# Layers 2 and 3 of the per-group epilogue rebuilt in feature-major form, with both normalising scales deferred to the layer-3 output

A Trainium2 kernel in raw Bass, reviewed for correctness before it was run.

## The reference

~~~python
import numpy as np
import jax
import jax.numpy as jnp
def _softmax(x, axis=-1):
    return jax.nn.softmax(x, axis=axis)
def _gelu(x):
    return jax.nn.gelu(x, approximate=True)
def _silu(x):
    return jax.nn.silu(x)
def _sigmoid(x):
    return jax.nn.sigmoid(x)
def _layernorm(x, axis=-1, eps=1e-05):
    m = jnp.mean(x, axis=axis, keepdims=True)
    v = jnp.var(x, axis=axis, keepdims=True)
    return (x - m) / jnp.sqrt(v + eps)
def _scatter_add(tgt, idx, src, axis=0):
    return tgt.at[idx].add(src)
def _segment_sum(src, seg, n):
    return jax.ops.segment_sum(src, seg, n)
kernel_name = 'mk_rec_standalone_d1_rec_r8_47949d'
def setup_inputs(seed: int=0):
    np.random.seed(seed)
    _w = jnp.asarray
    def _rec_inputs():
        import jax
        import jax.numpy as jnp
        _rk = jax.random.key(seed)
        r_x = jax.random.uniform(jax.random.fold_in(_rk, 1), (1024, 10240), jnp.float32, 0.0, 1)
        return r_x
    r_x = _rec_inputs()
    def _L0_rec_setup():
        import jax, jax.numpy as jnp
        import numpy as np
        F = 5120
        def leaky_relu(x):
            return jnp.maximum(0.05 * x, x)
        def layer_norm(x):
            mu = jnp.mean(x, axis=-1, keepdims=True)
            sigma = jnp.sqrt(jnp.mean((x - mu) ** 2, axis=-1, keepdims=True))
            return (x - mu) / sigma
        key = jax.random.key(seed)
        k_x, k1, k2, k3, k4 = jax.random.split(key, 5)
        B = 256
        x = jax.random.uniform(k_x, (B, 2 * F), dtype=jnp.float32)
        W1 = jax.random.normal(k1, (256, F), dtype=jnp.float32) * 0.01
        W2 = jax.random.normal(k2, (64, 256), dtype=jnp.float32) * 0.05
        W3 = jax.random.normal(k3, (8, 128), dtype=jnp.float32) * 0.1
        W4 = jax.random.normal(k4, (1, 8), dtype=jnp.float32) * 0.3
        return {'x': x, 'W1': W1, 'W2': W2, 'W3': W3, 'W4': W4}
    _L0_rec_all = _L0_rec_setup()
    _L0_rec_in = {k: v for k, v in _L0_rec_all.items() if k in ('W1', 'W2', 'W3', 'W4')}
    del _L0_rec_all
    return {'r_x': r_x, 'L0_rec_W1': _L0_rec_in['W1'], 'L0_rec_W2': _L0_rec_in['W2'], 'L0_rec_W3': _L0_rec_in['W3'], 'L0_rec_W4': _L0_rec_in['W4']}
def reference(r_x, L0_rec_W1, L0_rec_W2, L0_rec_W3, L0_rec_W4):
    import jax
    import jax.numpy as jnp
    def _L0_rec_ref(x, W1, W2, W3, W4):
        import jax, jax.numpy as jnp
        import numpy as np
        F = 5120
        def leaky_relu(x):
            return jnp.maximum(0.05 * x, x)
        def layer_norm(x):
            mu = jnp.mean(x, axis=-1, keepdims=True)
            sigma = jnp.sqrt(jnp.mean((x - mu) ** 2, axis=-1, keepdims=True))
            return (x - mu) / sigma
        x = x.reshape(-1, 2 * F)
        x1, x2 = (x[:, :F], x[:, F:])
        h1 = leaky_relu(layer_norm(x1 @ W1.T))
        h2 = leaky_relu(layer_norm(x2 @ W1.T))
        h1 = leaky_relu(layer_norm(h1 @ W2.T))
        h2 = leaky_relu(layer_norm(h2 @ W2.T))
        h = jnp.concatenate([h1, h2], axis=-1)
        h = leaky_relu(layer_norm(h @ W3.T))
        return h @ W4.T
    y = _L0_rec_ref(r_x, L0_rec_W1, L0_rec_W2, L0_rec_W3, L0_rec_W4)
    return y
_drawn_inputs = setup_inputs
def setup_inputs(seed=0):
    import zlib
    import numpy as np
    out = dict(_drawn_inputs(seed))
    spreads = {}
    factors = {}
    for name, (base, spread) in spreads.items():
        noise = np.random.default_rng([zlib.crc32(name.encode()), seed]).standard_normal(out[name].shape)
        drawn = base * np.exp(spread * noise) if base else spread * noise
        out[name] = jnp.asarray(drawn.astype(out[name].dtype))
    for name, factor in factors.items():
        out[name] = (out[name] * factor).astype(out[name].dtype)
    return out
~~~

## The kernel before

This version passed the check below.

~~~python
from contextlib import ExitStack
import concourse.bass as bass
from concourse import mybir
ALU = mybir.AluOpType
ACT = mybir.ActivationFunctionType
AX = mybir.AxisListType
F32 = mybir.dt.float32
F32R = mybir.dt.float32r
P = 128
F = 5120
N1, N2, N3 = 256, 64, 8
ROWS = 1024
CHUNKS = F // P
UC = 2
UNITS = CHUNKS // UC
RING = 4
ROUNDS = UNITS // RING
GR = 256
GROUPS = ROWS // GR
T = GR // P
GC = 2 * GR
TILES = ROWS // P
M = N1 // P
J = 2 * T
LEAK = 0.05
WARM_UP = 8
EPI = 12
def rec_kernel(nc, x, w1, w2, w3, w4, out):
    with ExitStack() as ctx:
        def sb(name, shape, dt=F32):
            return ctx.enter_context(nc.sbuf_tensor(name, shape, dt))
        def ps(name, shape):
            return ctx.enter_context(nc.psum_tensor(name, shape, F32))
        def sem(name):
            return ctx.enter_context(nc.semaphore(name))
        x_raw = sb("x_raw", [P, RING, UC * GC])
        x_hi = sb("x_hi", [P, RING, UC * GC], F32R)
        x_lo = sb("x_lo", [P, RING, UC * GC], F32R)
        w_raw = sb("w_raw", [P, UNITS, UC * N1])
        w_mean = sb("w_mean", [P, UNITS, UC])
        w_sum = sb("w_sum", [P, RING])
        unused = sb("unused", [P, N1])
        w_hi = sb("w_hi", [P, RING, UC * N1], F32R)
        w_lo = sb("w_lo", [P, RING, UC * N1], F32R)
        w2_sb = sb("w2_sb", [P, M, N2])
        w3_sb = sb("w3_sb", [P, 2 * N3])
        w2_mean = sb("w2_mean", [P, M])
        w3_mean = sb("w3_mean", [P, 2])
        w4_sb = sb("w4_sb", [P, T, N3])
        ident = sb("ident", [P, P])
        ones = sb("ones", [P, 1])
        zeros = sb("zeros", [P, GC], mybir.dt.bfloat16)
        h1_fm = sb("h1_fm", [P, M, GC])
        a1_fm = sb("a1_fm", [P, M, GC])
        sq1_fm = sb("sq1_fm", [P, M, GC])
        sq1_sum = sb("sq1_sum", [P, GC])
        h2 = sb("h2", [P, J, N2])
        a2 = sb("a2", [P, J, N2])
        a2_fm = sb("a2_fm", [P, T, P])
        sq2 = sb("sq2", [P, J, N2])
        h3 = sb("h3", [P, T, N3])
        a3 = sb("a3", [P, T, N3])
        weighted = sb("weighted", [P, T, N3])
        y_sum = sb("y_sum", [P, T])
        y = sb("y", [P, TILES])
        sq3 = sb("sq3", [P, T, N3])
        half3 = sb("half3", [P, T, N3])
        var = [sb(f"var{k}", [P, n]) for k, n in enumerate((J, J, T), 1)]
        inv = [sb(f"inv{k}", [P, n]) for k, n in enumerate((J, J, T), 1)]
        minus_half = sb("minus_half", [P, J])
        acc = ps("acc", [P, 2, M, GC])
        rows_ps = ps("rows_ps", [P, T, GC])
        feat_ps = ps("feat_ps", [P, T, GC])
        h2_ps = rows_ps[:, :, 0:2 * N2].rearrange("p t (h n) -> p t h n", h=2)
        h3_ps = rows_ps[:, :, 2 * N2:2 * N2 + 2 * N3].rearrange("p t (h n) -> p t h n", h=2)
        var1_ps = feat_ps[:, T - 1, P:P + J]
        a2_ps = feat_ps[:, :, 0:P]
        x_landed = [sem(f"x_landed{s}") for s in range(RING)]
        w_landed = [sem(f"w_landed{s}") for s in range(RING)]
        first_w_landed = sem("first_w_landed")
        first_x_landed = sem("first_x_landed")
        small_landed = sem("small_landed")
        w_mean_step = sem("w_mean_step")
        w23_centred = sem("w23_centred")
        zeros_ready = sem("zeros_ready")
        ident_zero = sem("ident_zero")
        ident_ready = sem("ident_ready")
        half_ready = sem("half_ready")
        ones_ready = sem("ones_ready")
        first_mean = sem("first_mean")
        first_sum = sem("first_sum")
        w_summed = sem("w_summed")
        mean_a_ready = sem("mean_a_ready")
        mean_b_ready = sem("mean_b_ready")
        first_hi = sem("first_hi")
        first_lo = sem("first_lo")
        hi_ready = sem("hi_ready")
        lo_ready = sem("lo_ready")
        multiplied = sem("multiplied")
        h1_copied = [sem(f"h1_copied{t}") for t in range(T)]
        a1_ready = sem("a1_ready")
        h1_squared = sem("h1_squared")
        sq1_summed = sem("sq1_summed")
        h2_summed = sem("h2_summed")
        h2_scaled = sem("h2_scaled")
        a2_ready = sem("a2_ready")
        a2_turned = sem("a2_turned")
        a2_copied = sem("a2_copied")
        h3_summed = sem("h3_summed")
        var1_summed = sem("var1_summed")
        var_ready = [sem(f"var{k}_ready") for k in (1, 2, 3)]
        inv_ready = [sem(f"inv{k}_ready") for k in (1, 2, 3)]
        y_ready = sem("y_ready")
        dve_step = sem("dve_step")
        y_stored = sem("y_stored")
        block = ctx.enter_context(nc.Block())
        @block.sync
        def _(sp):
            def load(g, r, s, first=False):
                u = r * RING + s
                if not first:
                    sp.wait_ge(lo_ready, g * UNITS + (r - 1) * RING + s + 1)
                if g is 0:
                    sp.dma_start(w_raw[:, bass.ds(u, 1), :],
                                 w1[bass.ds(u, 1)].rearrange("a p n -> p a n")).then_inc(w_landed[s], 16)
                sp.dma_start(x_raw[:, s, :],
                             x[g, bass.ds(u, 1)].rearrange("a p n -> p (a n)")).then_inc(x_landed[s], 16)
            sp.dma_start(w_raw[:, 0, 0:N1], w1[0, :, 0:N1]).then_inc(first_w_landed, 16)
            sp.dma_start(x_raw[:, 0, 0:GC], x[0, 0, :, 0:GC]).then_inc(first_x_landed, 16)
            sp.dma_start(w_raw[:, 0, N1:], w1[0, :, N1:]).then_inc(w_landed[0], 16)
            sp.dma_start(x_raw[:, 0, GC:], x[0, 0, :, GC:]).then_inc(x_landed[0], 16)
            for s in range(1, RING):
                load(0, 0, s, first=True)
            with sp.Fori(1, ROUNDS) as r:
                for s in range(RING):
                    load(0, r, s)
            sp.dma_start(w2_sb[:], w2).then_inc(small_landed, 16)
            sp.dma_start(w3_sb[:], w3).then_inc(small_landed, 16)
            sp.dma_start(w4_sb[:], w4.rearrange("(o t) n -> o t n", o=1).broadcast_to([P, T, N3]))\
                .then_inc(small_landed, 16)
            with sp.Fori(1, GROUPS) as g:
                with sp.Fori(0, ROUNDS) as r:
                    for s in range(RING):
                        load(g, r, s)
            sp.wait_ge(y_ready, GROUPS)
            sp.dma_start(out, y[:]).then_inc(y_stored, 16)
            sp.wait_ge(y_stored, 16)
        @block.gpsimd
        def _(pool):
            pool.memset(zeros[:], 0.0).then_inc(zeros_ready, 1)
            pool.memset(ident[:], 0.0).then_inc(ident_zero, 1)
            pool.memset(minus_half[:], -0.5).then_inc(half_ready, 1)
            pool.memset(ones[:], 1.0).then_inc(ones_ready, 1)
            pool.wait_ge(ident_zero, 1)
            pool.affine_select(out=ident[:], in_=ident[:], compare_op=ALU.not_equal, fill=1.0,
                               base=0, pattern=[[-1, P]], channel_multiplier=1).then_inc(ident_ready, 1)
            pool.wait_ge(half_ready, 1)
            def invert(e, layer):
                n = (J, J, T)[layer]
                pool.wait_ge(var_ready[layer], e + 1)
                pool.tensor_tensor(inv[layer][:], var[layer][:], minus_half[:, 0:n], ALU.pow)\
                    .then_inc(inv_ready[layer], 1)
            with pool.Fori(0, GROUPS) as e:
                for layer in range(3):
                    invert(e, layer)
        @block.scalar
        def _(act):
            def centre_w(u, s, c):
                return act.activation(w_hi[:, s, c * N1:(c + 1) * N1], w_raw[:, u, c * N1:(c + 1) * N1],
                                      ACT.Identity, bias=w_mean[:, u, c:c + 1], scale=1.0)
            def split_hi(g, r, s):
                u = r * RING + s
                if g is 0:
                    act.wait_ge(w_landed[s], 16 * (r + 1))
                    act.activation(unused[:], w_raw[:, u, N1:], ACT.Copy, scale=-1.0 / N1,
                                   accum_out=w_mean[:, u, 1:2]).then_inc(mean_b_ready, 1)
                act.wait_ge(x_landed[s], 16 * (g * ROUNDS + r + 1))
                if not (g is 0 and r is 0):
                    act.wait_ge(multiplied, g * UNITS + (r - 1) * RING + s + 1)
                act.copy(x_hi[:, s, :], x_raw[:, s, :])
                if g is 0:
                    act.wait_ge(mean_a_ready, u)
                    act.wait_ge(mean_b_ready, u)
                centre_w(u, s, 0)
                centre_w(u, s, 1).then_inc(hi_ready, 1)
            def copy_h1(e):
                act.wait_ge(multiplied, (e + 1) * UNITS)
                for t in range(T):
                    cols = slice(t * 2 * P, (t + 1) * 2 * P)
                    act.copy(h1_fm[:, 0, cols], acc[:, e % 2, 0, cols]).then_inc(h1_copied[t], 1)
            def square_h1(e):
                for t in range(T):
                    act.wait_ge(h1_copied[t], 2 * (e + 1))
                    cols = slice(t * 2 * P, (t + 1) * 2 * P)
                    act.activation(sq1_fm[:, :, cols], h1_fm[:, :, cols], ACT.Square, scale=N1 ** -0.5)\
                        .then_inc(h1_squared, 1)
            def scale_h2(e):
                act.wait_ge(inv_ready[0], e + 1)
                for t in range(T):
                    act.wait_ge(h2_summed, T * e + t + 1)
                    for h in range(2):
                        j = 2 * t + h
                        ins = act.activation(h2[:, j, :], h2_ps[:, t, h, :], ACT.Copy, scale=inv[0][:, j:j + 1])
                    ins.then_inc(h2_scaled, 1)
            def stages(e, n):
                if n == 2:
                    copy_h1(e)
                    square_h1(e)
                if n == 6:
                    scale_h2(e)
            act.wait_ge(first_mean, 1)
            centre_w(0, 0, 0)
            act.wait_ge(first_x_landed, 16)
            act.copy(x_hi[:, 0, 0:GC], x_raw[:, 0, 0:GC]).then_inc(first_hi, 1)
            act.wait_ge(first_mean, 2)
            centre_w(0, 0, 1)
            act.wait_ge(x_landed[0], 16)
            act.copy(x_hi[:, 0, GC:], x_raw[:, 0, GC:]).then_inc(hi_ready, 1)
            for s in range(1, RING):
                split_hi(0, 0, s)
            with act.Fori(1, ROUNDS) as r:
                for s in range(RING):
                    split_hi(0, r, s)
            with act.Fori(1, GROUPS) as g:
                for n in range(EPI):
                    split_hi(g, n // RING, n % RING)
                    stages(g - 1, n)
                with act.Fori(EPI // RING, ROUNDS) as r:
                    for s in range(RING):
                        split_hi(g, r, s)
            for n in range(EPI):
                stages(GROUPS - 1, n)
        @block.vector
        def _(dve):
            STEPS = 7
            taken = [0]
            def step(e, ins):
                taken[0] += 1
                ins.then_inc(dve_step, 1)
                dve.wait_ge(dve_step, STEPS * e + taken[0])
            def low_w(u, s, c):
                cols = slice(c * N1, (c + 1) * N1)
                return dve.scalar_tensor_tensor(out=w_lo[:, s, cols], in0=w_raw[:, u, cols],
                                                scalar=w_mean[:, u, c:c + 1], in1=w_hi[:, s, cols].bitcast(F32),
                                                op0=ALU.add, op1=ALU.subtract)
            def split_lo(g, r, s, next_unit=None):
                u = r * RING + s
                if next_unit:
                    r1, s1 = next_unit
                    u1 = r1 * RING + s1
                    dve.wait_ge(w_landed[s1], 16 * (r1 + 1))
                    dve.tensor_reduce(w_sum[:, s1:s1 + 1], w_raw[:, u1, 0:N1], AX.X, ALU.add).then_inc(w_summed, 1)
                dve.wait_ge(hi_ready, g * UNITS + u + 1)
                low_w(u, s, 0)
                low_w(u, s, 1)
                if next_unit:
                    dve.wait_ge(w_summed, u1)
                    dve.tensor_scalar(w_mean[:, u1, 0:1], w_sum[:, s1:s1 + 1], -1.0 / N1, None, ALU.mult)\
                        .then_inc(mean_a_ready, 1)
                dve.tensor_tensor(x_lo[:, s, :], x_raw[:, s, :], x_hi[:, s, :].bitcast(F32),
                                  ALU.subtract).then_inc(lo_ready, 1)
            def copy_h1(e):
                dve.wait_ge(multiplied, (e + 1) * UNITS)
                for t in range(T):
                    cols = slice(t * 2 * P, (t + 1) * 2 * P)
                    dve.tensor_copy(h1_fm[:, 1, cols], acc[:, e % 2, 1, cols]).then_inc(h1_copied[t], 1)
            def leaky(x):
                return dve.scalar_tensor_tensor(out=x, in0=x, scalar=LEAK, in1=x, op0=ALU.mult, op1=ALU.max)
            def leak1(e):
                for t in range(T):
                    dve.wait_ge(h1_copied[t], 2 * (e + 1))
                    cols = slice(t * 2 * P, (t + 1) * 2 * P)
                    h = h1_fm[:, :, cols]
                    dve.scalar_tensor_tensor(out=a1_fm[:, :, cols], in0=h, scalar=LEAK, in1=h,
                                             op0=ALU.mult, op1=ALU.max).then_inc(a1_ready, 1)
            def sum_squares1(e):
                for t in range(T):
                    dve.wait_ge(h1_squared, T * e + t + 1)
                    cols = slice(t * 2 * P, (t + 1) * 2 * P)
                    dve.tensor_tensor(sq1_sum[:, cols], sq1_fm[:, 0, cols], sq1_fm[:, 1, cols], ALU.add)\
                        .then_inc(sq1_summed, 1)
            def variance1(e):
                dve.wait_ge(var1_summed, e + 1)
                dve.tensor_copy(var[0][:], var1_ps).then_inc(var_ready[0], 1)
            def layer2(e):
                for t in range(T):
                    dve.wait_ge(h2_scaled, T * e + t + 1)
                    tile = slice(2 * t, 2 * t + 2)
                    dve.scalar_tensor_tensor(out=a2[:, tile, :], in0=h2[:, tile, :], scalar=LEAK,
                                             in1=h2[:, tile, :], op0=ALU.mult, op1=ALU.max).then_inc(a2_ready, 1)
                step(e, dve.scalar_tensor_tensor(out=sq2[:], in0=h2[:], scalar=1.0 / N2, in1=h2[:],
                                                 op0=ALU.mult, op1=ALU.mult))
                dve.tensor_reduce(var[1][:], sq2[:], AX.X, ALU.add).then_inc(var_ready[1], 1)
            def copy_a2(e):
                for t in range(T):
                    dve.wait_ge(a2_turned, T * e + t + 1)
                    dve.tensor_copy(a2_fm[:, t, :], a2_ps[:, t, :]).then_inc(a2_copied, 1)
            def layer3(e):
                dve.wait_ge(inv_ready[1], e + 1)
                for t in range(T):
                    dve.wait_ge(h3_summed, T * e + t + 1)
                    ins = dve.tensor_scalar(half3[:, t, :], h3_ps[:, t, 0, :], inv[1][:, 2 * t:2 * t + 1], None,
                                            ALU.mult)
                step(e, ins)
                for t in range(T):
                    ins = dve.scalar_tensor_tensor(out=h3[:, t, :], in0=h3_ps[:, t, 1, :],
                                                   scalar=inv[1][:, 2 * t + 1:2 * t + 2], in1=half3[:, t, :],
                                                   op0=ALU.mult, op1=ALU.add)
                step(e, ins)
                step(e, dve.scalar_tensor_tensor(out=sq3[:], in0=h3[:], scalar=1.0 / N3, in1=h3[:],
                                                 op0=ALU.mult, op1=ALU.mult))
                dve.tensor_reduce(var[2][:], sq3[:], AX.X, ALU.add).then_inc(var_ready[2], 1)
                step(e, dve.scalar_tensor_tensor(out=a3[:], in0=h3[:], scalar=LEAK, in1=h3[:],
                                                 op0=ALU.mult, op1=ALU.max))
                step(e, dve.tensor_tensor(weighted[:], a3[:], w4_sb[:], ALU.mult))
                step(e, dve.tensor_reduce(y_sum[:], weighted[:], AX.X, ALU.add))
                dve.wait_ge(inv_ready[2], e + 1)
                dve.tensor_tensor(y[:, bass.ds(e * T, T)], y_sum[:], inv[2][:], ALU.mult).then_inc(y_ready, 1)
            def stages(e, n):
                if n == 0:
                    taken[0] = 0
                if n == 2:
                    copy_h1(e)
                    leak1(e)
                    sum_squares1(e)
                if n == 5:
                    variance1(e)
                if n == 6:
                    layer2(e)
                if n == 7:
                    copy_a2(e)
                if n == 8:
                    layer3(e)
                    assert taken[0] == STEPS, taken[0]
            for c, landed in ((0, first_w_landed), (1, w_landed[0])):
                dve.wait_ge(landed, 16)
                dve.tensor_reduce(w_sum[:, c:c + 1], w_raw[:, 0, c * N1:(c + 1) * N1], AX.X, ALU.add)\
                    .then_inc(first_sum, 1)
                dve.wait_ge(first_sum, c + 1)
                dve.tensor_scalar(w_mean[:, 0, c:c + 1], w_sum[:, c:c + 1], -1.0 / N1, None, ALU.mult)\
                    .then_inc(first_mean, 1)
            dve.wait_ge(first_mean, 2)
            dve.wait_ge(first_hi, 1)
            low_w(0, 0, 0)
            dve.tensor_tensor(x_lo[:, 0, 0:GC], x_raw[:, 0, 0:GC], x_hi[:, 0, 0:GC].bitcast(F32),
                              ALU.subtract).then_inc(first_lo, 1)
            dve.wait_ge(w_landed[1], 16)
            dve.tensor_reduce(w_sum[:, 1:2], w_raw[:, 1, 0:N1], AX.X, ALU.add).then_inc(w_summed, 1)
            dve.wait_ge(hi_ready, 1)
            low_w(0, 0, 1)
            dve.wait_ge(w_summed, 1)
            dve.tensor_scalar(w_mean[:, 1, 0:1], w_sum[:, 1:2], -1.0 / N1, None, ALU.mult).then_inc(mean_a_ready, 1)
            dve.tensor_tensor(x_lo[:, 0, GC:], x_raw[:, 0, GC:], x_hi[:, 0, GC:].bitcast(F32),
                              ALU.subtract).then_inc(lo_ready, 1)
            for s in range(1, RING):
                split_lo(0, 0, s, ((s + 1) // RING, (s + 1) % RING))
            with dve.Fori(1, ROUNDS - 1) as r:
                for s in range(RING):
                    split_lo(0, r, s, (r + (s + 1) // RING, (s + 1) % RING))
            for s in range(RING):
                split_lo(0, ROUNDS - 1, s, (ROUNDS - 1, s + 1) if s + 1 < RING else None)
            dve.wait_ge(small_landed, 48)
            w3_blocks = w3_sb[:].rearrange("p (h n) -> p h n", h=2)
            dve.tensor_reduce(w2_mean[:], w2_sb[:], AX.X, ALU.add)
            dve.tensor_reduce(w3_mean[:], w3_blocks, AX.X, ALU.add).then_inc(w_mean_step, 1)
            dve.wait_ge(w_mean_step, 1)
            dve.tensor_scalar(w2_mean[:], w2_mean[:], 1.0 / N2, None, ALU.mult)
            dve.tensor_scalar(w3_mean[:], w3_mean[:], 1.0 / N3, None, ALU.mult).then_inc(w_mean_step, 1)
            dve.wait_ge(w_mean_step, 2)
            for k in range(2):
                dve.tensor_scalar(w2_sb[:, k, :], w2_sb[:, k, :], w2_mean[:, k:k + 1], None, ALU.subtract)
                ins = dve.tensor_scalar(w3_blocks[:, k, :], w3_blocks[:, k, :], w3_mean[:, k:k + 1], None,
                                        ALU.subtract)
            ins.then_inc(w23_centred, 1)
            with dve.Fori(1, GROUPS) as g:
                for n in range(EPI):
                    split_lo(g, n // RING, n % RING)
                    stages(g - 1, n)
                with dve.Fori(EPI // RING, ROUNDS) as r:
                    for s in range(RING):
                        split_lo(g, r, s)
            for n in range(EPI):
                stages(GROUPS - 1, n)
        @block.tensor
        def _(pe):
            def multiply(g, s, chunks, hi, lo, start=False):
                wh = w_hi[:, s, :].rearrange("p (c m n) -> p c m n", c=UC, m=M)
                wl = w_lo[:, s, :].rearrange("p (c m n) -> p c m n", c=UC, m=M)
                xh = x_hi[:, s, :].rearrange("p (c n) -> p c n", c=UC)
                xl = x_lo[:, s, :].rearrange("p (c n) -> p c n", c=UC)
                pe.wait_ge(*hi)
                for c in chunks:
                    for m in range(M):
                        pe.matmul(acc[:, g % 2, m, :], wh[:, c, m, :], xh[:, c, :],
                                  start=(start and c == 0), stop=False, skip_group_check=True)
                pe.wait_ge(*lo)
                for c in chunks:
                    for m in range(M):
                        pe.matmul(acc[:, g % 2, m, :], wh[:, c, m, :], xl[:, c, :],
                                  start=False, stop=False, skip_group_check=True)
                        ins = pe.matmul(acc[:, g % 2, m, :], wl[:, c, m, :], xh[:, c, :],
                                        start=False, stop=True, skip_group_check=True)
                return ins
            def unit(g, r, s, start=False):
                n = g * UNITS + r * RING + s + 1
                multiply(g, s, range(UC), (hi_ready, n), (lo_ready, n), start).then_inc(multiplied, 1)
            def layer2(e):
                for t in range(T):
                    pe.wait_ge(a1_ready, T * e + t + 1)
                    for h in range(2):
                        j = 2 * t + h
                        for m in range(M):
                            ins = pe.matmul(h2_ps[:, t, h, :], a1_fm[:, m, j * P:(j + 1) * P],
                                            w2_sb[:, m, :], start=(m == 0), stop=(m == M - 1))
                    ins.then_inc(h2_summed, 1)
            def sum_variance1(e):
                for t in range(T):
                    pe.wait_ge(sq1_summed, T * e + t + 1)
                    for j in range(2 * t, 2 * t + 2):
                        ins = pe.matmul(var1_ps[:, j:j + 1], sq1_sum[:, j * P:(j + 1) * P], ones[:],
                                        start=True, stop=True)
                ins.then_inc(var1_summed, 1)
            def turn_a2(e):
                for t in range(T):
                    pe.wait_ge(a2_ready, T * e + t + 1)
                    pe.transpose(a2_ps[:, t, :], a2[:, 2 * t:2 * t + 2, :].rearrange("p h n -> p (h n)"),
                                 ident[:]).then_inc(a2_turned, 1)
            def layer3(e):
                for t in range(T):
                    pe.wait_ge(a2_copied, T * e + t + 1)
                    pe.matmul(h3_ps[:, t].rearrange("p h n -> p (h n)"), a2_fm[:, t, :], w3_sb[:],
                              start=True, stop=True).then_inc(h3_summed, 1)
            def stages(e, n):
                if n == 1:
                    layer2(e)
                    sum_variance1(e)
                if n == 4:
                    turn_a2(e)
                if n == 5:
                    layer3(e)
            pe.wait_ge(zeros_ready, 1)
            for _ in range(WARM_UP):
                pe.matmul(feat_ps[:, 0, :], zeros[:, 0:P], zeros[:], start=True, stop=True)
            multiply(0, 0, [0], (first_hi, 1), (first_lo, 1), start=True)
            multiply(0, 0, [1], (hi_ready, 1), (lo_ready, 1)).then_inc(multiplied, 1)
            for s in range(1, RING):
                unit(0, 0, s)
            with pe.Fori(1, ROUNDS) as r:
                for s in range(RING):
                    unit(0, r, s)
            pe.wait_ge(ident_ready, 1)
            pe.wait_ge(ones_ready, 1)
            pe.wait_ge(w23_centred, 1)
            with pe.Fori(1, GROUPS) as g:
                for n in range(EPI):
                    unit(g, n // RING, n % RING, start=(n == 0))
                    stages(g - 1, n)
                with pe.Fori(EPI // RING, ROUNDS) as r:
                    for s in range(RING):
                        unit(g, r, s)
            for n in range(EPI):
                stages(GROUPS - 1, n)
def kernel(r_x, L0_rec_W1, L0_rec_W2, L0_rec_W3, L0_rec_W4):
    import numpy as np
    import concourse.bacc as bacc
    from concourse.bass_utils import run_bass_kernel_spmd
    x = np.asarray(r_x).reshape(P, GROUPS, T, 2, UNITS, UC, P)
    x = np.ascontiguousarray(x.transpose(1, 4, 6, 5, 2, 3, 0)).reshape(GROUPS, UNITS, P, UC * GC)
    w1 = np.asarray(L0_rec_W1).reshape(N1, UNITS, UC, P)
    w1 = np.ascontiguousarray(w1.transpose(1, 3, 2, 0)).reshape(UNITS, P, UC * N1)
    w2 = np.ascontiguousarray(np.asarray(L0_rec_W2).reshape(N2, M, P).transpose(2, 1, 0))
    w3 = np.zeros((2, N2, 2, N3), np.asarray(L0_rec_W3).dtype)
    for h in range(2):
        w3[h, :, h, :] = np.asarray(L0_rec_W3)[:, h * N2:(h + 1) * N2].T
    w3 = w3.reshape(P, 2 * N3)
    w4 = np.ascontiguousarray(np.concatenate([np.asarray(L0_rec_W4)] * T))
    nc = bacc.Bacc("TRN2", target_bir_lowering=False, num_devices=1)
    arrays = {"x": x, "w1": w1, "w2": w2, "w3": w3, "w4": w4}
    args = [nc.dram_tensor(n, a.shape, mybir.dt.from_np(a.dtype), kind="ExternalInput").ap() for n, a in arrays.items()]
    out = nc.dram_tensor("out", (P, TILES), F32, kind="ExternalOutput").ap()
    rec_kernel(nc, *args, out)
    r = run_bass_kernel_spmd(nc, [arrays], core_ids=[0])
    return np.asarray(r.results[0]["out"]).reshape(ROWS, 1)
~~~

## The change

The epilogue no longer scales layer 2 by the first inverse deviation and no longer transposes it on the tensor engine. Zero-padded W2 blocks act as the stationary operand, so layer 2 lands feature-major with both halves stacked on 128 partitions, ready to be layer 3's stationary operand. A positive scale commutes with the leaky activation, so both inverse deviations are applied to the 16 layer-3 columns. The second variance comes from a matmul of the squares against a two-column selector, divided by the first variance.

~~~diff
--- before.py
+++ after.py
@@ -41,51 +41,52 @@
         w_sum = sb("w_sum", [P, RING])
         unused = sb("unused", [P, N1])
         w_hi = sb("w_hi", [P, RING, UC * N1], F32R)
         w_lo = sb("w_lo", [P, RING, UC * N1], F32R)
-        w2_sb = sb("w2_sb", [P, M, N2])
+        w2_raw = sb("w2_raw", [P, M, N2])
+        w2_sb = sb("w2_sb", [P, 2, M, 2 * N2])
         w3_sb = sb("w3_sb", [P, 2 * N3])
         w2_mean = sb("w2_mean", [P, M])
         w3_mean = sb("w3_mean", [P, 2])
         w4_sb = sb("w4_sb", [P, T, N3])
-        ident = sb("ident", [P, P])
         ones = sb("ones", [P, 1])
+        half_ones = sb("half_ones", [P, 2])
         zeros = sb("zeros", [P, GC], mybir.dt.bfloat16)
         h1_fm = sb("h1_fm", [P, M, GC])
         a1_fm = sb("a1_fm", [P, M, GC])
         sq1_fm = sb("sq1_fm", [P, M, GC])
         sq1_sum = sb("sq1_sum", [P, GC])
-        h2 = sb("h2", [P, J, N2])
-        a2 = sb("a2", [P, J, N2])
+        h2_fm = sb("h2_fm", [P, T, P])
         a2_fm = sb("a2_fm", [P, T, P])
-        sq2 = sb("sq2", [P, J, N2])
+        sq2_fm = sb("sq2_fm", [P, T, P])
+        part3 = sb("part3", [P, T, 2, N3])
+        half3 = sb("half3", [P, T, 2, N3])
         h3 = sb("h3", [P, T, N3])
         a3 = sb("a3", [P, T, N3])
         weighted = sb("weighted", [P, T, N3])
         y_sum = sb("y_sum", [P, T])
         y = sb("y", [P, TILES])
         sq3 = sb("sq3", [P, T, N3])
-        half3 = sb("half3", [P, T, N3])
         var = [sb(f"var{k}", [P, n]) for k, n in enumerate((J, J, T), 1)]
         inv = [sb(f"inv{k}", [P, n]) for k, n in enumerate((J, J, T), 1)]
+        var1_inverse = sb("var1_inverse", [P, J])
         minus_half = sb("minus_half", [P, J])
         acc = ps("acc", [P, 2, M, GC])
-        rows_ps = ps("rows_ps", [P, T, GC])
-        feat_ps = ps("feat_ps", [P, T, GC])
-        h2_ps = rows_ps[:, :, 0:2 * N2].rearrange("p t (h n) -> p t h n", h=2)
-        h3_ps = rows_ps[:, :, 2 * N2:2 * N2 + 2 * N3].rearrange("p t (h n) -> p t h n", h=2)
-        var1_ps = feat_ps[:, T - 1, P:P + J]
-        a2_ps = feat_ps[:, :, 0:P]
+        h2_ps = ps("h2_ps", [P, T, GC])
+        h3_bank = ps("h3_bank", [P, GC])
+        var_bank = ps("var_bank", [P, GC])
+        h3_ps = h3_bank[:, 0:T * 2 * N3].rearrange("p (t h n) -> p t h n", t=T, h=2)
+        var1_ps = var_bank[:, 0:J]
+        var2_ps = var_bank[:, J:2 * J]
         x_landed = [sem(f"x_landed{s}") for s in range(RING)]
         w_landed = [sem(f"w_landed{s}") for s in range(RING)]
         first_w_landed = sem("first_w_landed")
         first_x_landed = sem("first_x_landed")
         small_landed = sem("small_landed")
         w_mean_step = sem("w_mean_step")
         w23_centred = sem("w23_centred")
         zeros_ready = sem("zeros_ready")
-        ident_zero = sem("ident_zero")
-        ident_ready = sem("ident_ready")
+        w2_zeroed = sem("w2_zeroed")
         half_ready = sem("half_ready")
         ones_ready = sem("ones_ready")
         first_mean = sem("first_mean")
         first_sum = sem("first_sum")
@@ -101,14 +102,15 @@
         a1_ready = sem("a1_ready")
         h1_squared = sem("h1_squared")
         sq1_summed = sem("sq1_summed")
         h2_summed = sem("h2_summed")
-        h2_scaled = sem("h2_scaled")
+        h2_copied = sem("h2_copied")
+        h2_squared = sem("h2_squared")
         a2_ready = sem("a2_ready")
-        a2_turned = sem("a2_turned")
-        a2_copied = sem("a2_copied")
         h3_summed = sem("h3_summed")
         var1_summed = sem("var1_summed")
+        var1_inverted = sem("var1_inverted")
+        var2_summed = sem("var2_summed")
         var_ready = [sem(f"var{k}_ready") for k in (1, 2, 3)]
         inv_ready = [sem(f"inv{k}_ready") for k in (1, 2, 3)]
         y_ready = sem("y_ready")
         dve_step = sem("dve_step")
@@ -133,9 +135,9 @@
                 load(0, 0, s, first=True)
             with sp.Fori(1, ROUNDS) as r:
                 for s in range(RING):
                     load(0, r, s)
-            sp.dma_start(w2_sb[:], w2).then_inc(small_landed, 16)
+            sp.dma_start(w2_raw[:], w2).then_inc(small_landed, 16)
             sp.dma_start(w3_sb[:], w3).then_inc(small_landed, 16)
             sp.dma_start(w4_sb[:], w4.rearrange("(o t) n -> o t n", o=1).broadcast_to([P, T, N3]))\
                 .then_inc(small_landed, 16)
             with sp.Fori(1, GROUPS) as g:
@@ -147,15 +149,16 @@
             sp.wait_ge(y_stored, 16)
         @block.gpsimd
         def _(pool):
             pool.memset(zeros[:], 0.0).then_inc(zeros_ready, 1)
-            pool.memset(ident[:], 0.0).then_inc(ident_zero, 1)
+            pool.memset(w2_sb[:], 0.0).then_inc(w2_zeroed, 1)
             pool.memset(minus_half[:], -0.5).then_inc(half_ready, 1)
+            pool.memset(half_ones[:], 0.0).then_inc(half_ready, 1)
             pool.memset(ones[:], 1.0).then_inc(ones_ready, 1)
-            pool.wait_ge(ident_zero, 1)
-            pool.affine_select(out=ident[:], in_=ident[:], compare_op=ALU.not_equal, fill=1.0,
-                               base=0, pattern=[[-1, P]], channel_multiplier=1).then_inc(ident_ready, 1)
-            pool.wait_ge(half_ready, 1)
+            pool.wait_ge(half_ready, 2)
+            for h in range(2):
+                pool.wait_ge(ones_ready, h + 1)
+                pool.memset(half_ones[h * N2:(h + 1) * N2, h:h + 1], 1.0).then_inc(ones_ready, 1)
             def invert(e, layer):
                 n = (J, J, T)[layer]
                 pool.wait_ge(var_ready[layer], e + 1)
                 pool.tensor_tensor(inv[layer][:], var[layer][:], minus_half[:, 0:n], ALU.pow)\
@@ -193,22 +196,20 @@
                     act.wait_ge(h1_copied[t], 2 * (e + 1))
                     cols = slice(t * 2 * P, (t + 1) * 2 * P)
                     act.activation(sq1_fm[:, :, cols], h1_fm[:, :, cols], ACT.Square, scale=N1 ** -0.5)\
                         .then_inc(h1_squared, 1)
-            def scale_h2(e):
-                act.wait_ge(inv_ready[0], e + 1)
+            def copy_h2(e):
                 for t in range(T):
                     act.wait_ge(h2_summed, T * e + t + 1)
-                    for h in range(2):
-                        j = 2 * t + h
-                        ins = act.activation(h2[:, j, :], h2_ps[:, t, h, :], ACT.Copy, scale=inv[0][:, j:j + 1])
-                    ins.then_inc(h2_scaled, 1)
+                    act.copy(h2_fm[:, t, :], h2_ps[:, t, 0:P]).then_inc(h2_copied, 1)
+                    act.activation(sq2_fm[:, t, :], h2_ps[:, t, 0:P], ACT.Square, scale=N2 ** -0.5)\
+                        .then_inc(h2_squared, 1)
             def stages(e, n):
                 if n == 2:
                     copy_h1(e)
                     square_h1(e)
-                if n == 6:
-                    scale_h2(e)
+                if n == 3:
+                    copy_h2(e)
             act.wait_ge(first_mean, 1)
             centre_w(0, 0, 0)
             act.wait_ge(first_x_landed, 16)
             act.copy(x_hi[:, 0, 0:GC], x_raw[:, 0, 0:GC]).then_inc(first_hi, 1)
@@ -281,33 +282,28 @@
                         .then_inc(sq1_summed, 1)
             def variance1(e):
                 dve.wait_ge(var1_summed, e + 1)
                 dve.tensor_copy(var[0][:], var1_ps).then_inc(var_ready[0], 1)
-            def layer2(e):
-                for t in range(T):
-                    dve.wait_ge(h2_scaled, T * e + t + 1)
-                    tile = slice(2 * t, 2 * t + 2)
-                    dve.scalar_tensor_tensor(out=a2[:, tile, :], in0=h2[:, tile, :], scalar=LEAK,
-                                             in1=h2[:, tile, :], op0=ALU.mult, op1=ALU.max).then_inc(a2_ready, 1)
-                step(e, dve.scalar_tensor_tensor(out=sq2[:], in0=h2[:], scalar=1.0 / N2, in1=h2[:],
-                                                 op0=ALU.mult, op1=ALU.mult))
-                dve.tensor_reduce(var[1][:], sq2[:], AX.X, ALU.add).then_inc(var_ready[1], 1)
-            def copy_a2(e):
-                for t in range(T):
-                    dve.wait_ge(a2_turned, T * e + t + 1)
-                    dve.tensor_copy(a2_fm[:, t, :], a2_ps[:, t, :]).then_inc(a2_copied, 1)
+                dve.wait_ge(var_ready[0], e + 1)
+                dve.reciprocal(var1_inverse[:], var[0][:]).then_inc(var1_inverted, 1)
+            def leak2(e):
+                for t in range(T):
+                    dve.wait_ge(h2_copied, T * e + t + 1)
+                    dve.scalar_tensor_tensor(out=a2_fm[:, t, :], in0=h2_fm[:, t, :], scalar=LEAK,
+                                             in1=h2_fm[:, t, :], op0=ALU.mult, op1=ALU.max).then_inc(a2_ready, 1)
+            def variance2(e):
+                dve.wait_ge(var2_summed, e + 1)
+                dve.wait_ge(var1_inverted, e + 1)
+                dve.tensor_tensor(var[1][:], var2_ps, var1_inverse[:], ALU.mult).then_inc(var_ready[1], 1)
             def layer3(e):
+                def each(inv_j):
+                    return inv_j[:].rearrange("p (t h o) -> p t h o", h=2, o=1).broadcast_to([P, T, 2, N3])
+                dve.wait_ge(inv_ready[0], e + 1)
+                dve.wait_ge(h3_summed, e + 1)
+                step(e, dve.tensor_tensor(part3[:], h3_ps, each(inv[0]), ALU.mult))
                 dve.wait_ge(inv_ready[1], e + 1)
-                for t in range(T):
-                    dve.wait_ge(h3_summed, T * e + t + 1)
-                    ins = dve.tensor_scalar(half3[:, t, :], h3_ps[:, t, 0, :], inv[1][:, 2 * t:2 * t + 1], None,
-                                            ALU.mult)
-                step(e, ins)
-                for t in range(T):
-                    ins = dve.scalar_tensor_tensor(out=h3[:, t, :], in0=h3_ps[:, t, 1, :],
-                                                   scalar=inv[1][:, 2 * t + 1:2 * t + 2], in1=half3[:, t, :],
-                                                   op0=ALU.mult, op1=ALU.add)
-                step(e, ins)
+                step(e, dve.tensor_tensor(half3[:], part3[:], each(inv[1]), ALU.mult))
+                step(e, dve.tensor_tensor(h3[:], half3[:, :, 0, :], half3[:, :, 1, :], ALU.add))
                 step(e, dve.scalar_tensor_tensor(out=sq3[:], in0=h3[:], scalar=1.0 / N3, in1=h3[:],
                                                  op0=ALU.mult, op1=ALU.mult))
                 dve.tensor_reduce(var[2][:], sq3[:], AX.X, ALU.add).then_inc(var_ready[2], 1)
                 step(e, dve.scalar_tensor_tensor(out=a3[:], in0=h3[:], scalar=LEAK, in1=h3[:],
@@ -324,12 +320,12 @@
                     leak1(e)
                     sum_squares1(e)
                 if n == 5:
                     variance1(e)
+                if n == 4:
+                    leak2(e)
                 if n == 6:
-                    layer2(e)
-                if n == 7:
-                    copy_a2(e)
+                    variance2(e)
                 if n == 8:
                     layer3(e)
                     assert taken[0] == STEPS, taken[0]
             for c, landed in ((0, first_w_landed), (1, w_landed[0])):
@@ -359,17 +355,21 @@
                     split_lo(0, r, s, (r + (s + 1) // RING, (s + 1) % RING))
             for s in range(RING):
                 split_lo(0, ROUNDS - 1, s, (ROUNDS - 1, s + 1) if s + 1 < RING else None)
             dve.wait_ge(small_landed, 48)
+            dve.wait_ge(w2_zeroed, 1)
             w3_blocks = w3_sb[:].rearrange("p (h n) -> p h n", h=2)
-            dve.tensor_reduce(w2_mean[:], w2_sb[:], AX.X, ALU.add)
+            dve.tensor_reduce(w2_mean[:], w2_raw[:], AX.X, ALU.add)
             dve.tensor_reduce(w3_mean[:], w3_blocks, AX.X, ALU.add).then_inc(w_mean_step, 1)
             dve.wait_ge(w_mean_step, 1)
             dve.tensor_scalar(w2_mean[:], w2_mean[:], 1.0 / N2, None, ALU.mult)
             dve.tensor_scalar(w3_mean[:], w3_mean[:], 1.0 / N3, None, ALU.mult).then_inc(w_mean_step, 1)
             dve.wait_ge(w_mean_step, 2)
+            for h in range(2):
+                for m in range(M):
+                    dve.tensor_scalar(w2_sb[:, h, m, h * N2:(h + 1) * N2], w2_raw[:, m, :], w2_mean[:, m:m + 1],
+                                      None, ALU.subtract)
             for k in range(2):
-                dve.tensor_scalar(w2_sb[:, k, :], w2_sb[:, k, :], w2_mean[:, k:k + 1], None, ALU.subtract)
                 ins = dve.tensor_scalar(w3_blocks[:, k, :], w3_blocks[:, k, :], w3_mean[:, k:k + 1], None,
                                         ALU.subtract)
             ins.then_inc(w23_centred, 1)
             with dve.Fori(1, GROUPS) as g:
@@ -409,48 +409,49 @@
                     pe.wait_ge(a1_ready, T * e + t + 1)
                     for h in range(2):
                         j = 2 * t + h
                         for m in range(M):
-                            ins = pe.matmul(h2_ps[:, t, h, :], a1_fm[:, m, j * P:(j + 1) * P],
-                                            w2_sb[:, m, :], start=(m == 0), stop=(m == M - 1))
+                            ins = pe.matmul(h2_ps[:, t, 0:P], w2_sb[:, h, m, :], a1_fm[:, m, j * P:(j + 1) * P],
+                                            start=(h == 0 and m == 0), stop=(h == 1 and m == M - 1))
                     ins.then_inc(h2_summed, 1)
             def sum_variance1(e):
                 for t in range(T):
                     pe.wait_ge(sq1_summed, T * e + t + 1)
                     for j in range(2 * t, 2 * t + 2):
                         ins = pe.matmul(var1_ps[:, j:j + 1], sq1_sum[:, j * P:(j + 1) * P], ones[:],
                                         start=True, stop=True)
                 ins.then_inc(var1_summed, 1)
-            def turn_a2(e):
+            def sum_variance2(e):
+                pe.wait_ge(var_ready[0], e + 1)
+                for t in range(T):
+                    pe.wait_ge(h2_squared, T * e + t + 1)
+                    ins = pe.matmul(var2_ps[:, 2 * t:2 * t + 2], sq2_fm[:, t, :], half_ones[:],
+                                    start=True, stop=True)
+                ins.then_inc(var2_summed, 1)
+            def layer3(e):
                 for t in range(T):
                     pe.wait_ge(a2_ready, T * e + t + 1)
-                    pe.transpose(a2_ps[:, t, :], a2[:, 2 * t:2 * t + 2, :].rearrange("p h n -> p (h n)"),
-                                 ident[:]).then_inc(a2_turned, 1)
-            def layer3(e):
-                for t in range(T):
-                    pe.wait_ge(a2_copied, T * e + t + 1)
-                    pe.matmul(h3_ps[:, t].rearrange("p h n -> p (h n)"), a2_fm[:, t, :], w3_sb[:],
-                              start=True, stop=True).then_inc(h3_summed, 1)
+                    ins = pe.matmul(h3_ps[:, t].rearrange("p h n -> p (h n)"), a2_fm[:, t, :], w3_sb[:],
+                                    start=True, stop=True)
+                ins.then_inc(h3_summed, 1)
             def stages(e, n):
                 if n == 1:
                     layer2(e)
                     sum_variance1(e)
                 if n == 4:
-                    turn_a2(e)
-                if n == 5:
+                    sum_variance2(e)
                     layer3(e)
             pe.wait_ge(zeros_ready, 1)
             for _ in range(WARM_UP):
-                pe.matmul(feat_ps[:, 0, :], zeros[:, 0:P], zeros[:], start=True, stop=True)
+                pe.matmul(h2_ps[:, 0, :], zeros[:, 0:P], zeros[:], start=True, stop=True)
             multiply(0, 0, [0], (first_hi, 1), (first_lo, 1), start=True)
             multiply(0, 0, [1], (hi_ready, 1), (lo_ready, 1)).then_inc(multiplied, 1)
             for s in range(1, RING):
                 unit(0, 0, s)
             with pe.Fori(1, ROUNDS) as r:
                 for s in range(RING):
                     unit(0, r, s)
-            pe.wait_ge(ident_ready, 1)
-            pe.wait_ge(ones_ready, 1)
+            pe.wait_ge(ones_ready, 3)
             pe.wait_ge(w23_centred, 1)
             with pe.Fori(1, GROUPS) as g:
                 for n in range(EPI):
                     unit(g, n // RING, n % RING, start=(n == 0))
~~~

## The check

The check is the build for the chip, then a run in the instruction-level simulator with its race detector on. The run must end, and the outputs must be finite and agree with the reference within bounds. The ways it can end:

A. it passes
B. a data race: two accesses to the same memory (SBUF, PSUM or DRAM) that nothing orders, a PSUM bank conflict among them
C. a semaphore race: a wait that different increments can meet, or an increment or clear that is not ordered with a wait and can change what the wait sees
D. deadlock or hang: instructions wait on each other for ever, whether the build finds the cycle, the simulator stops, or the run times out
E. NaN or inf turns up in an output or on the way
F. wrong values: finite, but they differ from the reference by more than the check allows
G. a read of memory that was never written or still holds another tile's data, or an access out of bounds
H. the build refuses the kernel: no space, an operand or instruction that the hardware rules do not allow, or a check of the builder such as low-precision accumulation
I. the chip stops the program with an error

## The review, before the run

**Waits across engines (deadlock).** The riskiest new wait is in PE stage 4: `pe.wait_ge(var_ready[0], e + 1)`, which DVE raises only in its stage 5.
- DVE reaches stage 5 after `split_lo` of unit 5, which needs ACT's `split_hi` of unit 5. That waits for `multiplied` of unit 1, and PE has already finished units 0 to 4.
- SP's load of unit 5 waits for `lo_ready` of unit 1, also done.
- `variance1` needs `var1_summed` from PE stage 1, which needs DVE and ACT stage 2.
- ACT stage 3 `copy_h2` needs `h2_summed` from PE stage 1. DVE stage 4 `leak2` needs ACT stage 3.
- DVE stage 6 needs `var2_summed` from PE stage 4. DVE unit 8 needs ACT unit 8, which needs `multiplied` of unit 4, issued before PE's stage-4 waits.

No cycle exists. The tail without units keeps the same order.

**Counts.**
- `h2_summed`, `h2_copied`, `h2_squared` and `a2_ready` rise by T per group and are waited at `T * e + t + 1`.
- `h3_summed` now rises once per group and is waited at `e + 1`.
- `layer3` has seven `step` calls (part3, half3, h3, sq3, a3, weighted, y_sum), matching `STEPS = 7`.
- `half_ready` reaches 2. `ones_ready` reaches 3, and each intermediate pool wait can be met only by the preceding memset. PE waits for 3.

**`var_bank`, the least trusted place.** Both variances share one bank.
- PE's var2 write waits for `var_ready[0]`, so DVE's read of `var1_ps` is over.
- DVE's read of `var2_ps` follows `var2_summed`.
- The next group's var1 write waits for `sq1_summed`. DVE raises that after `layer3`, which waited on `inv_ready[1]`; Pool raises that only after `variance2` completed.
- Each column group is one start-and-stop matmul. A later start clears written-bits in the bank but keeps data, as the Trainium skill's PSUM page states.

**Other PSUM.**
- `h2_ps`: ACT reads each bank after `h2_summed`. PE waits for `h2_squared` and, through `a2_ready`, for `h2_copied` before the next group overwrites it. The four matmuls per tile form one closed group.
- `h3_bank`: both tiles are written before the single `h3_summed`. The DVE read is stepped before the next `leak2` can release PE.
- Space: acc 4 banks, h2 2, h3 1, var 1, which is exactly 8. SBUF use stays far below the limit.

**SBUF reuse.**
- `h2_fm` and `sq2_fm`: ACT's next write waits for `h2_summed` of the next group, behind PE's waits and reads of this group.
- `a2_fm`: `leak2` of the next group follows DVE's wait on `h3_summed`.
- `var1_inverse`: the read is guarded by `var1_inverted`; its reuse follows `inv_ready[1]`.
- `inv[0]`: its reader is now a stepped DVE op, finished before `variance1` lets Pool rewrite it.
- Dropping ACT's wait on `inv_ready[0]` loses nothing. `square_h1` still needs both engines' `h1_copied`, and `copy_h1` needs `multiplied`, behind PE's `a1_ready` wait.

**Initialisation.** `w2_sb` is zeroed by Pool, and DVE waits for `w2_zeroed` before filling the diagonal blocks. PE waits for `w23_centred`. The `half_ones` memsets start at partitions 0 and 64 after the whole tensor is zeroed.

**Layout and operands.** Stationary `w2_sb[:, h, m, :]` is 128 by 128, so partition `h * 64 + n` holds half h. This matches the block-diagonal `w3_sb` rows and the `half_ones` selector. `each(inv)` expands [P, J] to [P, T, 2, N3] with j = 2t + h, matching `h3_ps`. Both PSUM-input `tensor_tensor` ops take only one PSUM operand. Three free dimensions fit the three-operand layout described in the Trainium skill's page on DVE scalar operands and state.

**Numerics.** The raw second variance times 1/var1 equals the scaled variance. h1 has deviation near 0.4, so fp32 has no range trouble. `N2 ** -0.5` is exactly 0.125. All tail matmuls stay fp32.

Chances: A 0.89, B 0.03, C 0.01, D 0.015, E 0.005, F 0.02, G 0.005, H 0.02, I 0.005.

Forecast: A.

## The result

The version passed the check.

## An earlier try

An earlier version of this change failed with a data race:

~~~text
RaceCondition: Serialization hazard (Pool instruction with Q7 core 4 writing SBUF partitions 64-79 then Pool instruction with Q7 core 0 writing SBUF partitions 64-79): the earlier instruction is Pool instruction #9 and engine Pool is only synchronized with Pool instructions through #8 when the current instruction issues; two Q7 cores both reading, or both writing, the same 16 SBUF partitions at the same time can corrupt data and hang the Pool engine (seen on trn2 hardware). Make the Pool engine wait for the earlier instruction's completion before it issues the current one.
Earlier instruction:
I-241 :  PL Memset out=[dt.float32@ones_set:[[1, 128], [1, 1]]] mode=Const constant=1065353216  update:S[ones_ready]++1
Current instruction:
I-244 :  PL Memset out=[dt.float32@half_ones_set+129:[[2, 64], [1, 1]]] mode=Const constant=1065353216  update:S[ones_ready]++1
~~~

From that version to this one:

~~~diff
--- before.py
+++ after.py
@@ -68,6 +68,7 @@
         sq3 = sb("sq3", [P, T, N3])
         var = [sb(f"var{k}", [P, n]) for k, n in enumerate((J, J, T), 1)]
         inv = [sb(f"inv{k}", [P, n]) for k, n in enumerate((J, J, T), 1)]
+        var1_inverse = sb("var1_inverse", [P, J])
         minus_half = sb("minus_half", [P, J])
         acc = ps("acc", [P, 2, M, GC])
         h2_ps = ps("h2_ps", [P, T, GC])
@@ -107,6 +108,7 @@
         a2_ready = sem("a2_ready")
         h3_summed = sem("h3_summed")
         var1_summed = sem("var1_summed")
+        var1_inverted = sem("var1_inverted")
         var2_summed = sem("var2_summed")
         var_ready = [sem(f"var{k}_ready") for k in (1, 2, 3)]
         inv_ready = [sem(f"inv{k}_ready") for k in (1, 2, 3)]
@@ -154,6 +156,7 @@
             pool.memset(ones[:], 1.0).then_inc(ones_ready, 1)
             pool.wait_ge(half_ready, 2)
             for h in range(2):
+                pool.wait_ge(ones_ready, h + 1)
                 pool.memset(half_ones[h * N2:(h + 1) * N2, h:h + 1], 1.0).then_inc(ones_ready, 1)
             def invert(e, layer):
                 n = (J, J, T)[layer]
@@ -280,6 +283,8 @@
             def variance1(e):
                 dve.wait_ge(var1_summed, e + 1)
                 dve.tensor_copy(var[0][:], var1_ps).then_inc(var_ready[0], 1)
+                dve.wait_ge(var_ready[0], e + 1)
+                dve.reciprocal(var1_inverse[:], var[0][:]).then_inc(var1_inverted, 1)
             def leak2(e):
                 for t in range(T):
                     dve.wait_ge(h2_copied, T * e + t + 1)
@@ -287,8 +292,8 @@
                                              in1=h2_fm[:, t, :], op0=ALU.mult, op1=ALU.max).then_inc(a2_ready, 1)
             def variance2(e):
                 dve.wait_ge(var2_summed, e + 1)
-                dve.wait_ge(var_ready[0], e + 1)
-                dve.tensor_tensor(var[1][:], var2_ps, var[0][:], ALU.mult).then_inc(var_ready[1], 1)
+                dve.wait_ge(var1_inverted, e + 1)
+                dve.tensor_tensor(var[1][:], var2_ps, var1_inverse[:], ALU.mult).then_inc(var_ready[1], 1)
             def layer3(e):
                 def each(inv_j):
                     return inv_j[:].rearrange("p (t h o) -> p t h o", h=2, o=1).broadcast_to([P, T, 2, N3])
~~~

## Why

**Pool memsets on the upper partitions.** The earlier try decides this place. It stopped on the `ones` memset against the `half_ones` memset at offset 129, which is partition 64, column 1, so `h = 1`. The two write different tensors, but both write partitions 64-79. The message puts core 4 on those partitions for the first memset and core 0 for the second. Pool was only known to be past #8, because `pool.wait_ge(half_ready, 2)` covers the `half_ones` zeroing but not the `ones` memset that follows it.

The passing version adds `pool.wait_ge(ones_ready, h + 1)`. At `h = 0` the only increment outstanding is that of `ones`; at `h = 1` only the `h = 0` memset is added. Each wait therefore has one meaning.

Pool's next instruction, `invert`, spans all partitions again. It waits for `var_ready[0]`. DVE raises that after `var1_summed`, and PE reaches `sum_variance1` only after `pe.wait_ge(ones_ready, 3)`. So the last memset has completed by then.

**Second variance.** Layer 2 is now unscaled, so the variance of the scaled layer is raw variance divided by `var1`. The product of the two inverses is then 1/sqrt(raw variance), as the reference needs. The earlier try multiplied by `var[0]`, which leaves an extra factor 1/`var1` that differs between a row's two halves; the layer-3 normalisation would not remove that. The race ended that run, so its values were not run. The reciprocal rereads a fresh result on its own engine, and `dve.wait_ge(var_ready[0], e + 1)` covers that.

**`var_bank`.** PE's second-variance write shares a bank with DVE's read of `var1_ps`. Only `pe.wait_ge(var_ready[0], e + 1)` orders them: `h2_squared` comes from ACT, and `a2_ready` from DVE before `variance1`. Dropping it would leave PE writing the bank while DVE may read it (not run).

**That wait and progress.** The waiter is PE, after units 0 to 4. The holder is DVE's `variance1`, after its unit 5. ACT's unit 5 needs `multiplied` through unit 1, already issued. In general DVE's unit n needs PE's unit n-4, so the ring alone would let `variance1` stand as late as stage 8. With `variance2` left at stage 6, placing `variance1` after it would already hang, since `variance2` waits for sums that PE makes behind this wait. At stage 9 `variance1` would also need PE's unit 5, which follows the wait, and the engines would hang (not run).

**`h2_ps`.** Four matmuls build one tile, and each writes all 128 partitions, the zero half of `w2_sb` included. `start=(h == 0 and m == 0)` opens the group once. Keeping the old `start=(m == 0)` would, since a start overwrites everything its matmul writes, overwrite half 0 with zeros at `h = 1` (not run).

**`h3_bank`.** Both tiles now share one bank. A single `h3_summed` after the second matmul, matched by `dve.wait_ge(h3_summed, e + 1)`, keeps DVE out until PE is done. The old per-tile increment would have let DVE read tile 0 while PE wrote tile 1 (not run).

**Bank count.** The arrays take 4 + 2 + 1 + 1 = 8 banks, all there are.

**Not settled.** The two runs do not show how close the outputs come to the bound, whether the multiplied variance would have failed, or which check would catch each slip named above.

## On a chip

The orders above rest on semaphores and on each engine's program order, so they do not depend on simulated timing, and the tool message says the Pool hazard was seen on trn2 hardware. Whether Pool's `pow`, DVE's `reciprocal` and the float32r products round on a chip as in the simulator rests on nothing shown.

## The review in hindsight

The forecast was right. Two steps that it needed were sound: placing PE's stage-4 wait against DVE's stage 5 with unit numbers, and "The raw second variance times 1/var1 equals the scaled variance", which is exactly the term the earlier try had wrong.

There is one real gap. The review passed the selector with "The `half_ones` memsets start at partitions 0 and 64 after the whole tensor is zeroed", treating it only as initialisation. It did note that each `ones_ready` wait has a single meaning, but not what those waits protect. The hazard lies between `ones` and `half_ones`, two different tensors, on the same partitions with different Q7 cores. The start partition in `half_ones[h * N2:(h + 1) * N2, h:h + 1]` beside the full-height `ones[:]` memset just before it was the sign to follow. The review also did not follow the order on to Pool's `invert`, which the code provides through PE.

## What to carry to other kernels

When a Pool instruction starts at a partition other than 0, compare it with every Pool instruction, earlier or later, that may be in flight with it on those partitions, even on another tensor; in the message above core 0 served partition 64. Put a completion wait between them, as the Trainium skill's GPSIMD page asks where one core reads what another wrote. When a normalising scale is moved past a later layer, rederive that layer's variance from the unscaled data. When tiles are packed into one PSUM bank, recheck the group's start flag and check that no reader's wait can be met while PE may still write the bank.
